# Wavelet phase with two equal overlapping column halves and a fold, reordered gate work, and a variance bank shared by ScalarE and VectorE

A Trainium2 kernel in raw Bass, reviewed for correctness before it was run.

## The reference

~~~python
import numpy as np
import jax
import jax.numpy as jnp
def _softmax(x, axis=-1):
    return jax.nn.softmax(x, axis=axis)
def _gelu(x):
    return jax.nn.gelu(x, approximate=True)
def _silu(x):
    return jax.nn.silu(x)
def _sigmoid(x):
    return jax.nn.sigmoid(x)
def _layernorm(x, axis=-1, eps=1e-5):
    m = jnp.mean(x, axis=axis, keepdims=True)
    v = jnp.var(x, axis=axis, keepdims=True)
    return (x - m) / jnp.sqrt(v + eps)
def _scatter_add(tgt, idx, src, axis=0):
    return tgt.at[idx].add(src)
def _segment_sum(src, seg, n):
    return jax.ops.segment_sum(src, seg, n)
kernel_name = 'mk_conv_seq_d1_conv_nchw64_c0af1e'
def setup_inputs(seed: int = 0):
    np.random.seed(seed)
    _w = jnp.asarray
    def _rec_inputs():
        import jax
        import jax.numpy as jnp
        _gk = jax.random.key(seed)
        x = -0.000125 + 0.9999 * jax.random.normal(jax.random.fold_in(_gk, 1), (2, 64, 512, 512), jnp.float32)
        return x
    x = _rec_inputs()
    def _L0_conv_setup():
        import jax, jax.numpy as jnp
        import numpy as np
        from jax import lax
        _REC_LO = np.array([0.23037781330885523, 0.7148465705525415, 0.6308807679295904, -0.02798376941698385, -0.18703481171888114, 0.030841381835986965, 0.032883011666982945, -0.010597401784997278], dtype=np.float32)
        _DEC_LO = _REC_LO[::-1].copy()
        _DEC_HI = (_REC_LO * np.array([-1.0, 1.0] * 4, dtype=np.float32)).copy()
        _FLEN = 8
        _K = 0.1
        _LN_EPS = 1e-05
        def _dwt_last(x):
            pad = [(0, 0)] * (x.ndim - 1) + [(_FLEN - 1, _FLEN - 1)]
            xe = jnp.pad(x, pad, mode='symmetric')[..., 1:]
            L = xe.shape[-1]
            lhs = xe.reshape(-1, 1, L)
            rhs = jnp.stack([jnp.asarray(_DEC_LO[::-1]), jnp.asarray(_DEC_HI[::-1])])[:, None, :]
            y = lax.conv_general_dilated(lhs, rhs, window_strides=(2,), padding='VALID')
            y = y.reshape(x.shape[:-1] + (2, y.shape[-1]))
            return (y[..., 0, :], y[..., 1, :])
        def _dwt_axis(x, axis):
            x = jnp.swapaxes(x, axis, -1)
            a, d = _dwt_last(x)
            return (jnp.swapaxes(a, axis, -1), jnp.swapaxes(d, axis, -1))
        key = jax.random.key(seed)
        k1, k2, k3 = jax.random.split(key, 3)
        B, C, H, W = (2, 64, 512, 512)
        x = jax.random.normal(k1, (B, C, H, W), dtype=jnp.float32)
        conv_w = jax.random.normal(k2, (C, C), dtype=jnp.float32) * (1.0 / np.sqrt(C))
        conv_b = jax.random.normal(k3, (C,), dtype=jnp.float32) * 0.01
        ln_w = jnp.ones((C,), dtype=jnp.float32)
        ln_b = jnp.zeros((C,), dtype=jnp.float32)
        return {'x': x, 'conv_w': conv_w, 'conv_b': conv_b, 'ln_w': ln_w, 'ln_b': ln_b}
    _L0_conv_all = _L0_conv_setup()
    _L0_conv_in = {k: v for k, v in _L0_conv_all.items() if k in ('conv_w', 'conv_b', 'ln_w', 'ln_b', )}
    del _L0_conv_all
    return {
        "x": x,
        "L0_conv_conv_w": _L0_conv_in["conv_w"],
        "L0_conv_conv_b": _L0_conv_in["conv_b"],
        "L0_conv_ln_w": _L0_conv_in["ln_w"],
        "L0_conv_ln_b": _L0_conv_in["ln_b"],
    }
def reference(x, L0_conv_conv_w, L0_conv_conv_b, L0_conv_ln_w, L0_conv_ln_b):
    import jax
    import jax.numpy as jnp
    def _L0_conv_ref(x, conv_w, conv_b, ln_w, ln_b):
        import jax, jax.numpy as jnp
        import numpy as np
        from jax import lax
        _REC_LO = np.array([0.23037781330885523, 0.7148465705525415, 0.6308807679295904, -0.02798376941698385, -0.18703481171888114, 0.030841381835986965, 0.032883011666982945, -0.010597401784997278], dtype=np.float32)
        _DEC_LO = _REC_LO[::-1].copy()
        _DEC_HI = (_REC_LO * np.array([-1.0, 1.0] * 4, dtype=np.float32)).copy()
        _FLEN = 8
        _K = 0.1
        _LN_EPS = 1e-05
        def _dwt_last(x):
            pad = [(0, 0)] * (x.ndim - 1) + [(_FLEN - 1, _FLEN - 1)]
            xe = jnp.pad(x, pad, mode='symmetric')[..., 1:]
            L = xe.shape[-1]
            lhs = xe.reshape(-1, 1, L)
            rhs = jnp.stack([jnp.asarray(_DEC_LO[::-1]), jnp.asarray(_DEC_HI[::-1])])[:, None, :]
            y = lax.conv_general_dilated(lhs, rhs, window_strides=(2,), padding='VALID')
            y = y.reshape(x.shape[:-1] + (2, y.shape[-1]))
            return (y[..., 0, :], y[..., 1, :])
        def _dwt_axis(x, axis):
            x = jnp.swapaxes(x, axis, -1)
            a, d = _dwt_last(x)
            return (jnp.swapaxes(a, axis, -1), jnp.swapaxes(d, axis, -1))
        B, C, H, W = x.shape
        aW, dW = _dwt_last(x)
        _, u_LH = _dwt_axis(aW, -2)
        u_HL, _ = _dwt_axis(dW, -2)
        gm = jnp.sqrt(u_LH ** 2 + u_HL ** 2 + 1e-08)
        g = 1.0 / (1.0 + gm ** 2 / _K ** 2)
        up = lambda t: jax.image.resize(t, (B, C, H, W), method='linear')
        u_k = x + up(g * u_LH) + up(g * u_HL)
        y = jnp.einsum('bchw,oc->bohw', u_k, conv_w) + conv_b[None, :, None, None]
        t = jnp.moveaxis(y, 1, -1)
        mu = jnp.mean(t, axis=-1, keepdims=True)
        var = jnp.mean((t - mu) ** 2, axis=-1, keepdims=True)
        t = (t - mu) / jnp.sqrt(var + _LN_EPS) * ln_w + ln_b
        return jnp.moveaxis(jax.nn.relu(t), -1, 1)
    def _gn(v, G=32, eps=1e-5):
        B_, C_, H_, W_ = v.shape
        g = v.reshape(B_, G, C_ // G, H_, W_)
        m = jnp.mean(g, axis=(2, 3, 4), keepdims=True)
        s = jnp.var(g, axis=(2, 3, 4), keepdims=True)
        return ((g - m) / jnp.sqrt(s + eps)).reshape(v.shape)
    def _ln_c(v, eps=1e-6):
        m = jnp.mean(v, axis=1, keepdims=True)
        s = jnp.var(v, axis=1, keepdims=True)
        return (v - m) / jnp.sqrt(s + eps)
    def _ln_t(v, eps=1e-5):
        m = jnp.mean(v, axis=-1, keepdims=True)
        s = jnp.var(v, axis=-1, keepdims=True)
        return (v - m) / jnp.sqrt(s + eps)
    def _to_tokens(v):
        B_, C_, H_, W_ = v.shape
        return v.reshape(B_, C_, H_ * W_).transpose(0, 2, 1)
    def _from_tokens(t, like):
        B_, C_, H_, W_ = like.shape
        return t.transpose(0, 2, 1).reshape(B_, C_, H_, W_)
    x = _L0_conv_ref(x, L0_conv_conv_w, L0_conv_conv_b, L0_conv_ln_w, L0_conv_ln_b)
    return x
_drawn_inputs = setup_inputs
def setup_inputs(seed=0):
    import zlib
    import numpy as np
    out = dict(_drawn_inputs(seed))
    spreads = {'L0_conv_ln_w': (1.0, 0.2), 'L0_conv_ln_b': (0.0, 0.1)}
    factors = {'L0_conv_conv_b': 5.937}
    for name, (base, spread) in spreads.items():
        noise = np.random.default_rng([zlib.crc32(name.encode()), seed]).standard_normal(out[name].shape)
        drawn = base * np.exp(spread * noise) if base else spread * noise
        out[name] = jnp.asarray(drawn.astype(out[name].dtype))
    for name, factor in factors.items():
        out[name] = (out[name] * factor).astype(out[name].dtype)
    return out
~~~

## The kernel before

This version passed the check below.

~~~python
from contextlib import ExitStack
import concourse.bass as bass
from concourse import mybir
import numpy as np
F32 = mybir.dt.float32
F32R = mybir.dt.float32r
ALU = mybir.AluOpType
ACT = mybir.ActivationFunctionType
AX = mybir.AxisListType
B, C, H, W = 2, 64, 512, 512
P = 128
NIMG = B * C
TAPS = 8
L = (H + TAPS - 1) // 2
NB = H // P
BW = P // 2 + 3
SPLIT = P
K_GATE = 0.1
LN_EPS = 1e-5
GATE_ONE = 1.0 + 1e-8 / K_GATE ** 2
MB = 88
MSTART = [0, MB, L - MB]
MPAD = L + 2
SEG = [(0, 172), (172, 170), (342, 170)]
SEGLOW = [0, 86, L - MB]
ROWS = 8
RG = ROWS // 2
TPS = B * RG
STEPS = H // ROWS
TRIPS = STEPS // 2
VB = 4
STAT = VB // 2 - 1
LAG = TPS + STAT + 2
def filter_bands():
    lo = np.array([0.23037781330885523, 0.7148465705525415, 0.6308807679295904, -0.02798376941698385,
                   -0.18703481171888114, 0.030841381835986965, 0.032883011666982945,
                   -0.010597401784997278], dtype=np.float32)
    hi = (lo * np.array([-1.0, 1.0] * 4, dtype=np.float32))[::-1]
    full = np.zeros((2, L, H), np.float32)
    for f, taps in enumerate((lo, hi)):
        for n in range(L):
            for k in range(TAPS):
                i = 2 * n - (TAPS - 2) + k
                i = -1 - i if i < 0 else 2 * H - 1 - i if i >= H else i
                full[f, n, i] += taps[k]
    bands = np.zeros((P, NB, 2, BW), np.float32)
    for q in range(NB):
        bands[:, q] = full[:, q * BW - 3 * q:q * BW - 3 * q + BW, q * P:(q + 1) * P].transpose(2, 0, 1)
    return bands
def lerp(n):
    s = (n + 0.5) * L / H - 0.5
    i = int(np.floor(s))
    f = s - i
    return i, (0.0 if i < 0 else 1.0 if i + 1 >= L else 1.0 - f), (1.0 if i < 0 else 0.0 if i + 1 >= L else f)
def column_upsampler():
    up = np.zeros((MB, W), np.float32)
    for (w0, n), low in zip(SEG, SEGLOW):
        for w in range(w0, w0 + n):
            i, a, b = lerp(w)
            for k, v in ((i, a), (i + 1, b)):
                if v:
                    up[k - low, w] = v
    return up
def row_weights():
    f = np.zeros((C, 2, H), np.float32)
    for h in range(H):
        _, a, b = lerp(h)
        f[:, 0, h], f[:, 1, h] = -a, -b
    return f.reshape(P, H)
def selectors():
    p = np.arange(P)
    parity = (p[:, None] % 2 == np.arange(2)[None]).astype(np.float32)
    mean = np.zeros((P, TPS // VB, P // VB), np.float32)
    spread = np.zeros((P, TPS, P), np.float32)
    for t in range(TPS):
        mean[p, t // VB, 2 * (t // VB) + p % 2] = 1.0 / C
        spread[P // VB * (t % VB) + 2 * (t // VB) + p % 2, t, p] = 1.0
    return parity, mean, spread
def build(nc, x, conv_wt, conv_b, ln_w, ln_b, c_bands, c_up, c_rows, c_parity, c_mean, c_spread, out):
    m_dram = nc.dram_tensor("m_scratch", (NIMG, MPAD, L), F32, kind="Internal").ap()
    x_img = x.rearrange("b c (q p) w -> (b c) p q w", p=P)
    x_step = x.rearrange("b c (s g r) w -> s b c g (r w)", g=2, r=RG)
    out_step = out.rearrange("b c (s g r) w -> s b c g (r w)", g=2, r=RG)
    with ExitStack() as ctx:
        def sb(name, shape, dt=F32):
            return ctx.enter_context(nc.sbuf_tensor(name, shape, dt))
        def sem(name):
            return ctx.enter_context(nc.semaphore(name))
        bands = sb("bands", [P, NB, 2, BW])
        up_in = sb("up_in", [MB, W])
        up_w = sb("up_w", [MB, W], F32R)
        rows_f = sb("rows_f", [P, H])
        parity = sb("parity", [P, 2])
        mean_sel = sb("mean_sel", [P, TPS // VB, P // VB])
        spread_sel = sb("spread_sel", [P, TPS, P], F32R)
        gate_one = sb("gate_one", [P, 1])
        zero_row = sb("zero_row", [P, L])
        w_t = sb("w_t", [P, C])
        w_cent = sb("w_cent", [P, C])
        w_sum = sb("w_sum", [P, 1])
        w_blk = sb("w_blk", [P, C, 2])
        b_rows = sb("b_rows", [P, C])
        b_sum = sb("b_sum", [P, 1])
        b_col = sb("b_col", [P, 1])
        b_cent = sb("b_cent", [P, 1])
        lnw_col = sb("lnw_col", [P, 1])
        lnb_col = sb("lnb_col", [P, 1])
        hl = sb("hl", [MB, 2, 3, L])
        det = sb("det", [MB, 2, 3, L])
        energy = sb("energy", [MB, 2, 3, L])
        logd = sb("logd", [MB, 3, L])
        rec = sb("rec", [MB, 2, 3, L])
        resid = sb("resid", [MB, 3, L])
        scaled = sb("scaled", [MB, 3, L])
        m_out = sb("m_out", [MB, 2, 3, L])
        x_rows = sb("x_rows", [P, 2, B, RG, W])
        m_rows = sb("m_rows", [P, 2, ROWS, B, L])
        w_rows = sb("w_rows", [P, 2, ROWS, C])
        q_hi = sb("q_hi", [MB, 2, 3, P], F32R)
        q_lo = sb("q_lo", [MB, 2, 3, P], F32R)
        y_sq = sb("y_sq", [P, 2 * VB, W])
        y = sb("y", [P, 2, B, RG, W])
        spread_in = m_rows[:].rearrange("p u r b l -> p (u r b l)")[:, 0:TPS * P].rearrange("p (t m) -> p t m", t=TPS)
        sq = y_sq[:].rearrange("p v w -> p (v w)")[0:MB, 0:2 * 3 * 2 * L].rearrange(
            "p (u k f n) -> p u k f n", u=2, k=3, f=2)
        x_in = y[:].rearrange("p u b r w -> p (u b r w)").rearrange("p (u q w) -> p u q w", u=4, q=NB)[:, 0:2]
        hfilt = x_rows[:].rearrange("p u b r w -> p (u b r w)")[:, 0:4 * NB * L].rearrange(
            "p (u q f n) -> p u q f n", u=2, q=NB, f=2)
        var = sb("var", [P, W])
        lvar = sb("lvar", [P, W])
        r_try = sb("r_try", [P, W])
        vr = sb("vr", [P, W])
        vrr = sb("vrr", [P, W])
        rstd = sb("rstd", [P, W])
        r_hi = sb("r_hi", [P, 2, W], F32R)
        r_lo = sb("r_lo", [P, 2, W], F32R)
        banks = ctx.enter_context(nc.psum_tensor("banks", [P, 8, 512], F32))
        const_in = sem("const_in")
        zero_set = sem("zero_set")
        pads_out = sem("pads_out")
        dve_chain = sem("dve_chain")
        ready = sem("ready")
        x_landed = [sem(f"x_landed{i}") for i in range(2)]
        m_stored = [sem(f"m_stored{i}") for i in range(2)]
        h_done = sem("h_done")
        h_act = sem("h_act")
        h_dve = sem("h_dve")
        w_done = sem("w_done")
        hl_done = sem("hl_done")
        sq_done = sem("sq_done")
        det_done = sem("det_done")
        energy_done = sem("energy_done")
        log_done = sem("log_done")
        rec_done = sem("rec_done")
        resid_done = sem("resid_done")
        scaled_done = sem("scaled_done")
        m_done = sem("m_done")
        xr_landed = [[sem(f"xr_landed{i}{b}") for b in range(B)] for i in range(2)]
        mr_landed = [sem(f"mr_landed{i}") for i in range(2)]
        y_stored = [[sem(f"y_stored{i}{b}") for b in range(B)] for i in range(2)]
        wr_done = sem("wr_done")
        q_done = sem("q_done")
        qhi_done = sem("qhi_done")
        q_copied = sem("q_copied")
        y_done = sem("y_done")
        ysq_done = sem("ysq_done")
        y_copied = sem("y_copied")
        v_done = sem("v_done")
        var_done = sem("var_done")
        lvar_done = sem("lvar_done")
        rtry_done = sem("rtry_done")
        vr_done = sem("vr_done")
        vrr_done = sem("vrr_done")
        rstd_done = sem("rstd_done")
        rhi_done = sem("rhi_done")
        r_done = sem("r_done")
        bc_done = sem("bc_done")
        norm_done = sem("norm_done")
        relu_done = sem("relu_done")
        NCONST = 11
        WREADY = 1
        block = ctx.enter_context(nc.Block())
        def h_bank(col_block):
            return banks[:, 2 * (col_block % 2):2 * (col_block % 2) + 2, :]
        def w_bank(row_block):
            return banks[0:MB, 4 + 2 * (row_block % 2):6 + 2 * (row_block % 2), 0:L]
        def q_bank(t):
            return banks[0:MB, t % 2, 0:3 * P].rearrange("p (s m) -> p s m", s=3)
        def y_bank(t):
            return banks[:, 2 + t % 2, :]
        def v_bank(step):
            return banks[:, 4 + step % 2, :]
        def bc_bank(t):
            return banks[:, 6 + t % 2, :]
        @block.sync
        def _(sp):
            for dst, src in ((bands[:], c_bands), (up_in[:], c_up), (rows_f[:], c_rows), (parity[:], c_parity),
                             (mean_sel[:], c_mean), (spread_in, c_spread)):
                sp.dma_start(dst, src).then_inc(const_in, 16)
            sp.dma_start(w_t[:], bass.AP(conv_wt.tensor, 0, [[C, C], [0, 2], [1, C]])).then_inc(const_in, 16)
            for col, src in ((b_col, conv_b), (lnw_col, ln_w), (lnb_col, ln_b)):
                sp.dma_start(col[:], bass.AP(src.tensor, 0, [[1, C], [0, 2], [1, 1]])).then_inc(const_in, 16)
            sp.dma_start(b_rows[:], bass.AP(conv_b.tensor, 0, [[0, P], [1, C]])).then_inc(const_in, 16)
            sp.wait_ge(zero_set, 1)
            sp.dma_start(m_dram[:, 0, :], zero_row[:]).then_inc(pads_out, 16)
            sp.dma_start(m_dram[:, MPAD - 1, :], zero_row[:]).then_inc(pads_out, 16)
            def load_image(i, u):
                sp.dma_start(x_in[:, u], x_img[i]).then_inc(x_landed[u], 16)
            load_image(0, 0)
            load_image(1, 1)
            with sp.Fori(1, NIMG // 2) as p:
                for u in range(2):
                    sp.wait_ge(h_done, 8 * p + NB * u - NB)
                    load_image(2 * p + u, u)
            def load_step(p, u, first):
                for b in range(B):
                    if not first:
                        sp.wait_ge(y_done, 2 * TPS * p + TPS * u - 2 * TPS + RG * b + RG)
                    sp.dma_start(x_rows[:, u, b].rearrange("p r w -> p (r w)"),
                                 x_step[2 * p + u, b]).then_inc(xr_landed[u][b], 16)
                if not first:
                    sp.wait_ge(q_done, 2 * TPS * p + TPS * u - TPS)
                for r in range(ROWS):
                    h2 = (2 * p + u) * (2 * ROWS) + 2 * r + 1
                    low = (h2 * L + H) // (2 * H)
                    for b in range(B):
                        src = m_dram[b * C:(b + 1) * C, bass.ds(low, 2), :]
                        sp.dma_start(m_rows[:, u, r, b, :], src).then_inc(mr_landed[u], 16)
            sp.wait_ge(pads_out, 32)
            for u in range(2):
                sp.wait_ge(m_stored[u], 3 * 16 * (NIMG // 2))
            for u in range(2):
                load_step(0, u, True)
            with sp.Fori(1, TRIPS) as p:
                for u in range(2):
                    load_step(p, u, False)
        @block.gpsimd
        def _(pool):
            def store_image(i, p, u):
                pool.wait_ge(m_done, 2 * p + u + 1)
                both = m_dram[i, 1:1 + 2 * MB, :].rearrange("(k p) w -> p k w", p=MB)
                pool.dma_start(both, m_out[:, u, 0:2, :]).then_inc(m_stored[u], 16)
                lap = 2 * MB - MSTART[2]
                cut = MB - 80
                pool.dma_start(m_dram[i, 1 + 2 * MB:1 + MSTART[2] + cut, :],
                               m_out[lap:cut, u, 2, :]).then_inc(m_stored[u], 16)
                pool.dma_start(m_dram[i, 1 + MSTART[2] + cut:1 + L, :],
                               m_out[cut:MB, u, 2, :]).then_inc(m_stored[u], 16)
            with pool.Fori(0, NIMG // 2) as p:
                for u in range(2):
                    store_image(2 * p + u, p, u)
            with pool.Fori(0, TRIPS) as p:
                for u in range(2):
                    for b in range(B):
                        pool.wait_ge(relu_done, 2 * TPS * p + TPS * u + RG * b + RG)
                        pool.dma_start(out_step[2 * p + u, b],
                                       y[:, u, b].rearrange("p r w -> p (r w)")).then_inc(y_stored[u][b], 16)
            for u in range(2):
                for b in range(B):
                    pool.wait_ge(y_stored[u][b], 16 * TRIPS)
        @block.tensor
        def _(pe):
            def h_filters(i2, u, first=False):
                pe.wait_ge(x_landed[u], 16 * i2 + 16)
                for q in range(NB):
                    if not (first and q < 2):
                        done = 8 * i2 + NB * u + q - 1
                        pe.wait_ge(h_act, done)
                        pe.wait_ge(h_dve, done)
                    o = h_bank(q)
                    low = o[:, 0, 0:2 * SPLIT].rearrange("p (f n) -> p f n", f=2)
                    high = o[:, 1, 0:2 * (L - SPLIT)].rearrange("p (f n) -> p f n", f=2)
                    def mm(dst, k, rhs, start, stop):
                        return nc.tensor.matmul(dst, x_in[:, u, k, q * P:(q + 1) * P], rhs,
                                                start=start, stop=stop, skip_group_check=True)
                    mm(low[:, :, 0:BW], 0, bands[:, 0], True, False)
                    mm(low[:, :, 64:SPLIT], 1, bands[:, 1, :, 0:64], False, True)
                    mm(high[:, :, 0:3], 1, bands[:, 1, :, 64:BW], True, False)
                    mm(high[:, :, 0:BW], 2, bands[:, 2], False, False)
                    mm(high[:, :, 64:131], 3, bands[:, 3], False, True).then_inc(h_done, 1)
            def w_filters(i2, u, first=False):
                all_copied = 8 * i2 + NB * u + NB
                pe.wait_ge(h_act, all_copied)
                pe.wait_ge(h_dve, all_copied)
                for k in range(3):
                    if not (first and k < 2):
                        done = 6 * i2 + 3 * u + k - 1
                        pe.wait_ge(hl_done, done)
                        pe.wait_ge(det_done, done)
                    o = w_bank(3 * u + k)
                    for f in range(2):
                        for q in range(NB):
                            last = nc.tensor.matmul(o[:, f, 64 * q:64 * q + BW],
                                                    hfilt[:, u, q, 1 - f, MSTART[k]:MSTART[k] + MB],
                                                    bands[:, q, f, :], start=(q == 0), stop=(q == NB - 1),
                                                    skip_group_check=True)
                    last.then_inc(w_done, 1)
            pe.wait_ge(const_in, 16 * NCONST)
            h_filters(0, 0, first=True)
            h_filters(0, 1)
            w_filters(0, 0, first=True)
            h_filters(1, 0)
            w_filters(0, 1)
            with pe.Fori(1, NIMG // 2 - 1) as p:
                h_filters(p, 1)
                w_filters(p, 0)
                h_filters(p + 1, 0)
                w_filters(p, 1)
            h_filters(NIMG // 2 - 1, 1)
            w_filters(NIMG // 2 - 1, 0)
            w_filters(NIMG // 2 - 1, 1)
            def conv_m(p, k):
                p, k = p + k // (2 * TPS), k % (2 * TPS)
                u, t = k // TPS, k % TPS
                b, r = t // RG, t % RG
                if t == 0:
                    pe.wait_ge(mr_landed[u], 16 * ROWS * B * p + 16 * ROWS * B)
                    pe.wait_ge(wr_done, 2 * p + u + 1)
                if not (isinstance(p, int) and p == 0 and k < 2):
                    pe.wait_ge(q_copied, 2 * TPS * p + k - 1)
                o = q_bank(k)
                for s in range(3):
                    cols = o[:, s, :].rearrange("p (c g) -> p g c", g=2)
                    for g in range(2):
                        last = nc.tensor.matmul(cols[:, g, :],
                                                m_rows[:, u, RG * g + r, b, SEGLOW[s]:SEGLOW[s] + MB],
                                                w_rows[:, u, RG * g + r, :], start=True, stop=True)
                last.then_inc(q_done, 1)
            def conv_x(p, k):
                u, t = k // TPS, k % TPS
                b, r = t // RG, t % RG
                if r == 0:
                    pe.wait_ge(xr_landed[u][b], 16 * p + 16)
                if not (isinstance(p, int) and p == 0 and k < 2):
                    pe.wait_ge(y_copied, 2 * TPS * p + k - 1)
                o = y_bank(k)
                nc.tensor.matmul(o, w_blk[:].rearrange("p c g -> p (c g)"), x_rows[:, u, b, r, :],
                                 start=True, stop=False, skip_group_check=True)
                pe.wait_ge(q_copied, 2 * TPS * p + k + 1)
                for s, (w0, n) in enumerate(SEG):
                    for part in (q_hi, q_lo):
                        last = nc.tensor.matmul(o[:, w0:w0 + n], part[:, k % 2, s, :], up_w[:, w0:w0 + n],
                                                start=False, stop=(s == 2 and part is q_lo), skip_group_check=True)
                last.then_inc(y_done, 1)
            def variances(p, k):
                u, v = (k % (2 * TPS)) // TPS, k % TPS // VB
                pe.wait_ge(ysq_done, 2 * TPS * p + k + VB)
                if v == 0 and not (isinstance(p, int) and p == 0):
                    pe.wait_ge(var_done, 2 * p + k // TPS - 1)
                for t in range(VB):
                    rows = slice(P // VB * t, P // VB * (t + 1))
                    last = nc.tensor.matmul(v_bank(u)[rows, :], mean_sel[:, v, :], y_sq[:, (k + t) % (2 * VB), :],
                                            start=(v == 0), stop=(v == TPS // VB - 1))
                last.then_inc(v_done, 1)
            def spread(p, k, first=False):
                u, t = (k % (2 * TPS)) // TPS, k % TPS
                if t == 0:
                    pe.wait_ge(r_done, 2 * p + k // TPS + 1)
                if not (first and k < 2):
                    pe.wait_ge(norm_done, 2 * TPS * p + k - 1)
                nc.tensor.matmul(bc_bank(k), spread_sel[:, t, :], r_hi[:, u, :], start=True, stop=False)
                nc.tensor.matmul(bc_bank(k), spread_sel[:, t, :], r_lo[:, u, :],
                                 start=False, stop=True).then_inc(bc_done, 1)
            def trip(p, first=False, last=False):
                for k in range(2 * TPS):
                    if not (last and k == 2 * TPS - 1):
                        conv_m(p, k + 1)
                    if not (first and k < LAG):
                        spread(p, k - LAG, first)
                    if k % VB == STAT and not (first and k < VB):
                        variances(p, k - STAT - VB)
                    conv_x(p, k)
            pe.wait_ge(ready, WREADY)
            for bank_user in (h_act, h_dve):
                pe.wait_ge(bank_user, NB * NIMG)
            for bank_user in (hl_done, det_done):
                pe.wait_ge(bank_user, 3 * NIMG)
            conv_m(0, 0)
            trip(0, first=True)
            with pe.Fori(1, TRIPS - 1) as p:
                trip(p)
            trip(TRIPS - 1, last=True)
            variances(TRIPS, -VB)
            for k in range(-LAG, 0):
                spread(TRIPS, k)
        @block.scalar
        def _(act):
            nc.scalar.preload_act_table_set("natural_log_exp_and_others")
            act.wait_ge(ready, WREADY)
            def copy_h(i2, u, q):
                act.wait_ge(h_done, 8 * i2 + NB * u + q + 1)
                if q == 0 and not (isinstance(i2, int) and i2 == 0):
                    act.wait_ge(w_done, 6 * i2 + 3 * u - 3)
                nc.scalar.copy(hfilt[:, u, q, :, 0:SPLIT],
                               h_bank(q)[:, 0, 0:2 * SPLIT].rearrange("p (f n) -> p f n", f=2)).then_inc(h_act, 1)
            def squares(i2, u):
                for k in range(3):
                    act.wait_ge(w_done, 6 * i2 + 3 * u + k + 1)
                    if k == 0 and not (isinstance(i2, int) and i2 == 0):
                        act.wait_ge(energy_done, 2 * i2 + u - 1)
                    o = w_bank(3 * u + k)
                    nc.scalar.activation(sq[:, u, k], o, ACT.Square, scale=1.0 / K_GATE).then_inc(sq_done, 1)
                    nc.scalar.copy(hl[:, u, k, :], o[:, 1, :]).then_inc(hl_done, 1)
            def log(i2, u):
                act.wait_ge(energy_done, 2 * i2 + u + 1)
                if not (isinstance(i2, int) and i2 == 0 and u == 0):
                    act.wait_ge(rec_done, 2 * i2 + u)
                nc.scalar.activation(logd[:], energy[:, u], ACT.Ln, bias=gate_one[0:MB, :]).then_inc(log_done, 1)
            def exp(i2, u):
                act.wait_ge(log_done, 2 * i2 + u + 1)
                if not (isinstance(i2, int) and i2 == 0):
                    act.wait_ge(m_done, 2 * i2 + u - 1)
                nc.scalar.activation(rec[:, u], logd[:], ACT.Exp, scale=-1.0).then_inc(rec_done, 1)
            def step(i2, u, before=True, after=True):
                n2, nu = i2 + u, 1 - u
                b2, bu = i2 - 1 + u, 1 - u
                for q in range(NB):
                    if after:
                        copy_h(n2, nu, q)
                    if before and q == 0:
                        log(b2, bu)
                    if before and q == 1:
                        exp(b2, bu)
                squares(i2, u)
            for q in range(NB):
                copy_h(0, 0, q)
            step(0, 0, before=False)
            step(0, 1)
            with act.Fori(1, NIMG // 2 - 1) as p:
                step(p, 0)
                step(p, 1)
            step(NIMG // 2 - 1, 0)
            step(NIMG // 2 - 1, 1, after=False)
            log(NIMG // 2 - 1, 1)
            exp(NIMG // 2 - 1, 1)
            def copy_q(p, k):
                act.wait_ge(q_done, 2 * TPS * p + k + 1)
                if not (isinstance(p, int) and p == 0 and k < 2):
                    act.wait_ge(y_done, 2 * TPS * p + k - 1)
                nc.scalar.copy(q_hi[:, k % 2], q_bank(k)).then_inc(qhi_done, 1)
            def square_y(p, k):
                u, b, r = k // TPS, k % TPS // RG, k % RG
                act.wait_ge(y_copied, 2 * TPS * p + k + 1)
                if k % VB == 0 and not (isinstance(p, int) and p == 0 and k < 2 * VB):
                    act.wait_ge(v_done, 2 * TPS // VB * p + k // VB - 1)
                nc.scalar.activation(y_sq[:, k % (2 * VB), :], y[:, u, b, r, :], ACT.Square).then_inc(ysq_done, 1)
            def first_rsqrt(n, first):
                act.wait_ge(var_done, n + 1)
                if not first:
                    act.wait_ge(rstd_done, n)
                nc.scalar.activation(lvar[:], var[:], ACT.Ln).then_inc(lvar_done, 1)
                act.wait_ge(lvar_done, n + 1)
                nc.scalar.activation(r_try[:], lvar[:], ACT.Exp, scale=-0.5).then_inc(rtry_done, 1)
            def relu(p, k):
                k %= 2 * TPS
                u, b, r = k // TPS, k % TPS // RG, k % RG
                act.wait_ge(norm_done, relu_at(p, k))
                nc.scalar.activation(y[:, u, b, r, :], y[:, u, b, r, :], ACT.Relu, scale=lnw_col[:],
                                     bias=lnb_col[:]).then_inc(relu_done, 1)
            def relu_at(p, k):
                return 2 * TPS * p + k + 1
            def trip(p, first=False, last=False):
                for k in range(2 * TPS):
                    if not (last and k == 2 * TPS - 1):
                        copy_q(p, k + 1)
                    if k % TPS == STAT and not (first and k < TPS):
                        first_rsqrt(2 * p + k // TPS - 1, first and k < 2 * TPS)
                    square_y(p, k)
                    if k >= LAG:
                        relu(p, k - LAG)
                    elif not first:
                        relu(p - 1, k - LAG + 2 * TPS)
            copy_q(0, 0)
            trip(0, first=True)
            with act.Fori(1, TRIPS - 1) as p:
                trip(p)
            trip(TRIPS - 1, last=True)
            first_rsqrt(STEPS - 1, False)
            for k in range(2 * TPS - LAG, 2 * TPS):
                relu(TRIPS - 1, k)
        @block.vector
        def _(dve):
            nc.vector.memset(zero_row[:], 0.0).then_inc(zero_set, 1)
            nc.vector.memset(gate_one[:], GATE_ONE)
            dve.wait_ge(const_in, 16 * NCONST)
            nc.vector.tensor_copy(spread_sel[:], spread_in)
            nc.vector.tensor_copy(up_w[:], up_in[:])
            nc.vector.reduce_sum(w_sum[:], w_t[:], AX.X)
            nc.vector.reduce_sum(b_sum[:], b_rows[:], AX.X).then_inc(dve_chain, 1)
            dve.wait_ge(dve_chain, 1)
            nc.vector.tensor_scalar(w_sum[:], w_sum[:], -1.0 / C, None, ALU.mult)
            nc.vector.tensor_scalar(b_sum[:], b_sum[:], -1.0 / C, None, ALU.mult).then_inc(dve_chain, 1)
            dve.wait_ge(dve_chain, 2)
            nc.vector.tensor_scalar(w_cent[:], w_t[:], w_sum[:], None, ALU.add)
            nc.vector.tensor_scalar(b_cent[:], b_col[:], b_sum[:], None, ALU.add).then_inc(dve_chain, 1)
            dve.wait_ge(dve_chain, 3)
            nc.vector.tensor_tensor(w_blk[:], w_cent[:].unsqueeze(2).to_broadcast([P, C, 2]),
                                    parity[:].unsqueeze(1).to_broadcast([P, C, 2]), ALU.mult).then_inc(ready, 1)
            def copy_h(i2, u, q):
                dve.wait_ge(h_done, 8 * i2 + NB * u + q + 1)
                if q == 0 and not (isinstance(i2, int) and i2 == 0):
                    dve.wait_ge(w_done, 6 * i2 + 3 * u - 3)
                nc.vector.tensor_copy(hfilt[:, u, q, :, SPLIT:L],
                                      h_bank(q)[:, 1, 0:2 * (L - SPLIT)].rearrange("p (f n) -> p f n", f=2)
                                      ).then_inc(h_dve, 1)
            def details(i2, u):
                for k in range(3):
                    dve.wait_ge(hl_done, 6 * i2 + 3 * u + k + 1)
                    if k == 0 and not (isinstance(i2, int) and i2 == 0):
                        dve.wait_ge(scaled_done, 2 * i2 + u - 1)
                    nc.vector.tensor_tensor(det[:, u, k, :], w_bank(3 * u + k)[:, 0, :], hl[:, u, k, :],
                                            ALU.add).then_inc(det_done, 1)
                dve.wait_ge(sq_done, 6 * i2 + 3 * u + 3)
                if not (isinstance(i2, int) and i2 == 0):
                    dve.wait_ge(resid_done, 2 * i2 + u - 1)
                nc.vector.tensor_tensor(energy[:, u], sq[:, u, :, 0, :], sq[:, u, :, 1, :],
                                        ALU.add).then_inc(energy_done, 1)
            def gate(i2, u, part):
                n = 2 * i2 + u + 1
                if part == 0:
                    dve.wait_ge(rec_done, n)
                    nc.vector.scalar_tensor_tensor(resid[:], energy[:, u], GATE_ONE, rec[:, u],
                                                   ALU.add, ALU.mult).then_inc(resid_done, 1)
                if part == 1:
                    dve.wait_ge(resid_done, n)
                    dve.wait_ge(det_done, 3 * n)
                    nc.vector.scalar_tensor_tensor(scaled[:], resid[:], -2.0, det[:, u],
                                                   ALU.add, ALU.mult).then_inc(scaled_done, 1)
                if part == 2:
                    dve.wait_ge(scaled_done, n)
                    if not (isinstance(i2, int) and i2 == 0):
                        dve.wait_ge(m_stored[u], 3 * 16 * i2)
                    nc.vector.tensor_tensor(m_out[:, u], scaled[:], rec[:, u], ALU.mult).then_inc(m_done, 1)
            def step(i2, u, before=True, after=True):
                for q in range(NB):
                    if after:
                        copy_h(i2 + u, 1 - u, q)
                    if before and q >= 1:
                        gate(i2 - 1 + u, 1 - u, q - 1)
                details(i2, u)
            for q in range(NB):
                copy_h(0, 0, q)
            step(0, 0, before=False)
            step(0, 1)
            with dve.Fori(1, NIMG // 2 - 1) as p:
                step(p, 0)
                step(p, 1)
            step(NIMG // 2 - 1, 0)
            step(NIMG // 2 - 1, 1, after=False)
            for part in range(3):
                gate(NIMG // 2 - 1, 1, part)
            def row_weights_of(p, u, first=False):
                if not first:
                    dve.wait_ge(q_done, 2 * TPS * p + TPS * u - TPS)
                f = rows_f[:, bass.ds((2 * p + u) * ROWS, ROWS)]
                nc.vector.tensor_tensor(w_rows[:, u], f.unsqueeze(2).to_broadcast([P, ROWS, C]),
                                        w_cent[:].unsqueeze(1).to_broadcast([P, ROWS, C]),
                                        ALU.mult).then_inc(wr_done, 1)
            def copy_y(p, k):
                u, b, r = k // TPS, k % TPS // RG, k % RG
                dve.wait_ge(y_done, 2 * TPS * p + k + 1)
                if r == 0 and not (isinstance(p, int) and p == 0):
                    dve.wait_ge(y_stored[u][b], 16 * p)
                nc.vector.tensor_scalar(y[:, u, b, r, :], y_bank(k), b_cent[:], None, ALU.add).then_inc(y_copied, 1)
            def split_q(p, k):
                dve.wait_ge(qhi_done, 2 * TPS * p + k + 1)
                if not (isinstance(p, int) and p == 0 and k < 2):
                    dve.wait_ge(y_done, 2 * TPS * p + k - 1)
                nc.vector.tensor_tensor(q_lo[:, k % 2], q_bank(k), q_hi[:, k % 2].bitcast(F32),
                                        ALU.subtract).then_inc(q_copied, 1)
            def read_variance(n, u, first):
                dve.wait_ge(v_done, TPS // VB * n + TPS // VB)
                if not first:
                    dve.wait_ge(vr_done, n)
                nc.vector.tensor_scalar(var[:], v_bank(u), LN_EPS, None, ALU.add).then_inc(var_done, 1)
            def finish_rsqrt(n, p2, u):
                dve.wait_ge(rtry_done, n + 1)
                nc.vector.tensor_tensor(vr[:], var[:], r_try[:], ALU.mult).then_inc(vr_done, 1)
                dve.wait_ge(vr_done, n + 1)
                nc.vector.scalar_tensor_tensor(vrr[:], vr[:], -0.5, r_try[:], ALU.mult, ALU.mult).then_inc(vrr_done, 1)
                dve.wait_ge(vrr_done, n + 1)
                nc.vector.scalar_tensor_tensor(rstd[:], vrr[:], 1.5, r_try[:], ALU.add, ALU.mult).then_inc(rstd_done, 1)
                dve.wait_ge(rstd_done, n + 1)
                if p2 is not None:
                    dve.wait_ge(bc_done, p2)
                nc.vector.tensor_copy(r_hi[:, u, :], rstd[:]).then_inc(rhi_done, 1)
                dve.wait_ge(rhi_done, n + 1)
                nc.vector.tensor_tensor(r_lo[:, u, :], rstd[:], r_hi[:, u, :].bitcast(F32),
                                        ALU.subtract).then_inc(r_done, 1)
            def normalise(p, k):
                u, b, r = k // TPS, k % TPS // RG, k % RG
                dve.wait_ge(bc_done, 2 * TPS * p + k + 1)
                nc.vector.tensor_tensor(y[:, u, b, r, :], bc_bank(k), y[:, u, b, r, :], ALU.mult).then_inc(norm_done, 1)
            def trip(p, first=False, last=False):
                for k in range(2 * TPS):
                    u = k // TPS
                    stats = k % TPS == STAT and not (first and k < TPS)
                    if not (last and k == 2 * TPS - 1):
                        split_q(p, k + 1)
                    if stats:
                        read_variance(2 * p + u - 1, 1 - u, first and u == 1)
                    copy_y(p, k)
                    if k >= LAG:
                        normalise(p, k - LAG)
                    elif not first:
                        normalise(p - 1, k - LAG + 2 * TPS)
                    if stats:
                        free = None if first else 2 * TPS * p + TPS * u - 2 * TPS
                        finish_rsqrt(2 * p + u - 1, free, 1 - u)
                    if k % TPS == STAT + 1 and not (last and u == 1):
                        row_weights_of(p + u, 1 - u, first and u == 0)
            row_weights_of(0, 0, first=True)
            split_q(0, 0)
            trip(0, first=True)
            with dve.Fori(1, TRIPS - 1) as p:
                trip(p)
            trip(TRIPS - 1, last=True)
            read_variance(STEPS - 1, 1, False)
            finish_rsqrt(STEPS - 1, 2 * TPS * TRIPS - 2 * TPS, 1)
            for k in range(2 * TPS - LAG, 2 * TPS):
                normalise(TRIPS - 1, k)
_INS = ['x', 'L0_conv_conv_w', 'L0_conv_conv_b', 'L0_conv_ln_w', 'L0_conv_ln_b']
_OUTS = [((B, C, H, W), 'float32')]
def kernel(**inputs):
    import numpy as _np
    import concourse.bacc as _bacc
    from concourse import mybir as _mybir
    from concourse.bass_utils import run_bass_kernel_spmd as _run
    nc = _bacc.Bacc("TRN2", target_bir_lowering=False, num_devices=1)
    arrays, args = {}, []
    given = [(name, inputs[name]) for name in _INS]
    given[1] = ("conv_w_transposed", _np.asarray(given[1][1]).T)
    parity, mean, spread = selectors()
    given += [("bands", filter_bands()), ("up", column_upsampler()), ("rows", row_weights()),
              ("parity", parity), ("mean", mean), ("spread", spread)]
    for name, a in given:
        a = _np.ascontiguousarray(a)
        arrays[f"in_{name}_dram"] = a
        args.append(nc.dram_tensor(f"in_{name}_dram", a.shape, _mybir.dt.from_np(a.dtype), kind="ExternalInput").ap())
    for i, (shape, dtype) in enumerate(_OUTS):
        dt = _mybir.dt.from_np(_np.dtype(dtype))
        args.append(nc.dram_tensor(f"out_{i}_dram", shape, dt, kind="ExternalOutput").ap())
    build(nc, *args)
    r = _run(nc, [arrays], core_ids=[0])
    got = tuple(r.results[0][f"out_{i}_dram"] for i in range(len(_OUTS)))
    return got[0]
~~~

## The change

The first filter now splits its 259 outputs into two equal halves of 131. Each PSUM bank takes two whole band matmuls, and a small VectorE add folds the three overlapping columns in `hfilt` before the second filter reads them. The stores of `m_out` skip the rows that belong to the unfolded duplicates. Energy and gate work is spread through the VectorE step to shorten the waits between engines. In the second phase the variance matmuls move to the front of a PE slot, and ScalarE takes `Ln` straight from the variance bank with the epsilon as bias, so the logarithm no longer waits for a VectorE copy.

~~~diff
--- before.py
+++ after.py
@@ -13,14 +13,15 @@
 TAPS = 8
 L = (H + TAPS - 1) // 2
 NB = H // P
 BW = P // 2 + 3
-SPLIT = P
+HALF = P + 3
+LAP = 2 * HALF - L
 K_GATE = 0.1
 LN_EPS = 1e-5
 GATE_ONE = 1.0 + 1e-8 / K_GATE ** 2
 MB = 88
-MSTART = [0, MB, L - MB]
+MSTART = [0, MB, 2 * HALF - MB]
 MPAD = L + 2
 SEG = [(0, 172), (172, 170), (342, 170)]
 SEGLOW = [0, 86, L - MB]
 ROWS = 8
@@ -93,8 +94,9 @@
         parity = sb("parity", [P, 2])
         mean_sel = sb("mean_sel", [P, TPS // VB, P // VB])
         spread_sel = sb("spread_sel", [P, TPS, P], F32R)
         gate_one = sb("gate_one", [P, 1])
+        ln_eps = sb("ln_eps", [P, 1])
         zero_row = sb("zero_row", [P, L])
         w_t = sb("w_t", [P, C])
         w_cent = sb("w_cent", [P, C])
         w_sum = sb("w_sum", [P, 1])
@@ -123,9 +125,9 @@
         spread_in = m_rows[:].rearrange("p u r b l -> p (u r b l)")[:, 0:TPS * P].rearrange("p (t m) -> p t m", t=TPS)
         sq = y_sq[:].rearrange("p v w -> p (v w)")[0:MB, 0:2 * 3 * 2 * L].rearrange(
             "p (u k f n) -> p u k f n", u=2, k=3, f=2)
         x_in = y[:].rearrange("p u b r w -> p (u b r w)").rearrange("p (u q w) -> p u q w", u=4, q=NB)[:, 0:2]
-        hfilt = x_rows[:].rearrange("p u b r w -> p (u b r w)")[:, 0:4 * NB * L].rearrange(
+        hfilt = x_rows[:].rearrange("p u b r w -> p (u b r w)")[:, 0:4 * NB * 2 * HALF].rearrange(
             "p (u q f n) -> p u q f n", u=2, q=NB, f=2)
         var = sb("var", [P, W])
         lvar = sb("lvar", [P, W])
         r_try = sb("r_try", [P, W])
@@ -144,8 +146,9 @@
         m_stored = [sem(f"m_stored{i}") for i in range(2)]
         h_done = sem("h_done")
         h_act = sem("h_act")
         h_dve = sem("h_dve")
+        folded = sem("folded")
         w_done = sem("w_done")
         hl_done = sem("hl_done")
         sq_done = sem("sq_done")
         det_done = sem("det_done")
@@ -180,9 +183,10 @@
         NCONST = 11
         WREADY = 1
         block = ctx.enter_context(nc.Block())
         def h_bank(col_block):
-            return banks[:, 2 * (col_block % 2):2 * (col_block % 2) + 2, :]
+            pair = banks[:, 2 * (col_block % 2):2 * (col_block % 2) + 2, 0:2 * HALF]
+            return pair.rearrange("p h (f n) -> p h f n", f=2)
         def w_bank(row_block):
             return banks[0:MB, 4 + 2 * (row_block % 2):6 + 2 * (row_block % 2), 0:L]
         def q_bank(t):
             return banks[0:MB, t % 2, 0:3 * P].rearrange("p (s m) -> p s m", s=3)
@@ -227,9 +231,9 @@
                         src = m_dram[b * C:(b + 1) * C, bass.ds(low, 2), :]
                         sp.dma_start(m_rows[:, u, r, b, :], src).then_inc(mr_landed[u], 16)
             sp.wait_ge(pads_out, 32)
             for u in range(2):
-                sp.wait_ge(m_stored[u], 3 * 16 * (NIMG // 2))
+                sp.wait_ge(m_stored[u], 4 * 16 * (NIMG // 2))
             for u in range(2):
                 load_step(0, u, True)
             with sp.Fori(1, TRIPS) as p:
                 for u in range(2):
@@ -237,16 +241,12 @@
         @block.gpsimd
         def _(pool):
             def store_image(i, p, u):
                 pool.wait_ge(m_done, 2 * p + u + 1)
-                both = m_dram[i, 1:1 + 2 * MB, :].rearrange("(k p) w -> p k w", p=MB)
-                pool.dma_start(both, m_out[:, u, 0:2, :]).then_inc(m_stored[u], 16)
-                lap = 2 * MB - MSTART[2]
-                cut = MB - 80
-                pool.dma_start(m_dram[i, 1 + 2 * MB:1 + MSTART[2] + cut, :],
-                               m_out[lap:cut, u, 2, :]).then_inc(m_stored[u], 16)
-                pool.dma_start(m_dram[i, 1 + MSTART[2] + cut:1 + L, :],
-                               m_out[cut:MB, u, 2, :]).then_inc(m_stored[u], 16)
+                for k, at, rows, n in ((0, 0, MB, 0), (1, 0, P - MB, MB),
+                                       (1, HALF - MB, L - MB - P, P), (2, 0, MB, L - MB)):
+                    pool.dma_start(m_dram[i, 1 + n:1 + n + rows, :],
+                                   m_out[at:at + rows, u, k, :]).then_inc(m_stored[u], 16)
             with pool.Fori(0, NIMG // 2) as p:
                 for u in range(2):
                     store_image(2 * p + u, p, u)
             with pool.Fori(0, TRIPS) as p:
@@ -267,22 +267,16 @@
                         done = 8 * i2 + NB * u + q - 1
                         pe.wait_ge(h_act, done)
                         pe.wait_ge(h_dve, done)
                     o = h_bank(q)
-                    low = o[:, 0, 0:2 * SPLIT].rearrange("p (f n) -> p f n", f=2)
-                    high = o[:, 1, 0:2 * (L - SPLIT)].rearrange("p (f n) -> p f n", f=2)
-                    def mm(dst, k, rhs, start, stop):
-                        return nc.tensor.matmul(dst, x_in[:, u, k, q * P:(q + 1) * P], rhs,
-                                                start=start, stop=stop, skip_group_check=True)
-                    mm(low[:, :, 0:BW], 0, bands[:, 0], True, False)
-                    mm(low[:, :, 64:SPLIT], 1, bands[:, 1, :, 0:64], False, True)
-                    mm(high[:, :, 0:3], 1, bands[:, 1, :, 64:BW], True, False)
-                    mm(high[:, :, 0:BW], 2, bands[:, 2], False, False)
-                    mm(high[:, :, 64:131], 3, bands[:, 3], False, True).then_inc(h_done, 1)
+                    for k in range(NB):
+                        n = 64 * (k % 2)
+                        last = nc.tensor.matmul(o[:, k // 2, :, n:n + BW], x_in[:, u, k, q * P:(q + 1) * P],
+                                                bands[:, k], start=(k % 2 == 0), stop=(k % 2 == 1),
+                                                skip_group_check=True)
+                    last.then_inc(h_done, 1)
             def w_filters(i2, u, first=False):
-                all_copied = 8 * i2 + NB * u + NB
-                pe.wait_ge(h_act, all_copied)
-                pe.wait_ge(h_dve, all_copied)
+                pe.wait_ge(folded, 2 * i2 + u + 1)
                 for k in range(3):
                     if not (first and k < 2):
                         done = 6 * i2 + 3 * u + k - 1
                         pe.wait_ge(hl_done, done)
@@ -362,14 +356,14 @@
                 nc.tensor.matmul(bc_bank(k), spread_sel[:, t, :], r_lo[:, u, :],
                                  start=False, stop=True).then_inc(bc_done, 1)
             def trip(p, first=False, last=False):
                 for k in range(2 * TPS):
+                    if k % VB == STAT and not (first and k < VB):
+                        variances(p, k - STAT - VB)
                     if not (last and k == 2 * TPS - 1):
                         conv_m(p, k + 1)
                     if not (first and k < LAG):
                         spread(p, k - LAG, first)
-                    if k % VB == STAT and not (first and k < VB):
-                        variances(p, k - STAT - VB)
                     conv_x(p, k)
             pe.wait_ge(ready, WREADY)
             for bank_user in (h_act, h_dve):
                 pe.wait_ge(bank_user, NB * NIMG)
@@ -390,10 +384,9 @@
             def copy_h(i2, u, q):
                 act.wait_ge(h_done, 8 * i2 + NB * u + q + 1)
                 if q == 0 and not (isinstance(i2, int) and i2 == 0):
                     act.wait_ge(w_done, 6 * i2 + 3 * u - 3)
-                nc.scalar.copy(hfilt[:, u, q, :, 0:SPLIT],
-                               h_bank(q)[:, 0, 0:2 * SPLIT].rearrange("p (f n) -> p f n", f=2)).then_inc(h_act, 1)
+                nc.scalar.copy(hfilt[:, u, q, :, 0:HALF], h_bank(q)[:, 0]).then_inc(h_act, 1)
             def squares(i2, u):
                 for k in range(3):
                     act.wait_ge(w_done, 6 * i2 + 3 * u + k + 1)
                     if k == 0 and not (isinstance(i2, int) and i2 == 0):
@@ -416,11 +409,10 @@
                 b2, bu = i2 - 1 + u, 1 - u
                 for q in range(NB):
                     if after:
                         copy_h(n2, nu, q)
-                    if before and q == 0:
+                    if before and q == 1:
                         log(b2, bu)
-                    if before and q == 1:
                         exp(b2, bu)
                 squares(i2, u)
             for q in range(NB):
                 copy_h(0, 0, q)
@@ -443,13 +435,13 @@
                 act.wait_ge(y_copied, 2 * TPS * p + k + 1)
                 if k % VB == 0 and not (isinstance(p, int) and p == 0 and k < 2 * VB):
                     act.wait_ge(v_done, 2 * TPS // VB * p + k // VB - 1)
                 nc.scalar.activation(y_sq[:, k % (2 * VB), :], y[:, u, b, r, :], ACT.Square).then_inc(ysq_done, 1)
-            def first_rsqrt(n, first):
-                act.wait_ge(var_done, n + 1)
+            def first_rsqrt(n, u, first):
+                act.wait_ge(v_done, TPS // VB * n + TPS // VB)
                 if not first:
                     act.wait_ge(rstd_done, n)
-                nc.scalar.activation(lvar[:], var[:], ACT.Ln).then_inc(lvar_done, 1)
+                nc.scalar.activation(lvar[:], v_bank(u), ACT.Ln, bias=ln_eps[:]).then_inc(lvar_done, 1)
                 act.wait_ge(lvar_done, n + 1)
                 nc.scalar.activation(r_try[:], lvar[:], ACT.Exp, scale=-0.5).then_inc(rtry_done, 1)
             def relu(p, k):
                 k %= 2 * TPS
@@ -463,9 +455,9 @@
                 for k in range(2 * TPS):
                     if not (last and k == 2 * TPS - 1):
                         copy_q(p, k + 1)
                     if k % TPS == STAT and not (first and k < TPS):
-                        first_rsqrt(2 * p + k // TPS - 1, first and k < 2 * TPS)
+                        first_rsqrt(2 * p + k // TPS - 1, 1 - k // TPS, first)
                     square_y(p, k)
                     if k >= LAG:
                         relu(p, k - LAG)
                     elif not first:
@@ -474,15 +466,16 @@
             trip(0, first=True)
             with act.Fori(1, TRIPS - 1) as p:
                 trip(p)
             trip(TRIPS - 1, last=True)
-            first_rsqrt(STEPS - 1, False)
+            first_rsqrt(STEPS - 1, 1, False)
             for k in range(2 * TPS - LAG, 2 * TPS):
                 relu(TRIPS - 1, k)
         @block.vector
         def _(dve):
             nc.vector.memset(zero_row[:], 0.0).then_inc(zero_set, 1)
             nc.vector.memset(gate_one[:], GATE_ONE)
+            nc.vector.memset(ln_eps[:], LN_EPS)
             dve.wait_ge(const_in, 16 * NCONST)
             nc.vector.tensor_copy(spread_sel[:], spread_in)
             nc.vector.tensor_copy(up_w[:], up_in[:])
             nc.vector.reduce_sum(w_sum[:], w_t[:], AX.X)
@@ -499,18 +492,21 @@
             def copy_h(i2, u, q):
                 dve.wait_ge(h_done, 8 * i2 + NB * u + q + 1)
                 if q == 0 and not (isinstance(i2, int) and i2 == 0):
                     dve.wait_ge(w_done, 6 * i2 + 3 * u - 3)
-                nc.vector.tensor_copy(hfilt[:, u, q, :, SPLIT:L],
-                                      h_bank(q)[:, 1, 0:2 * (L - SPLIT)].rearrange("p (f n) -> p f n", f=2)
-                                      ).then_inc(h_dve, 1)
-            def details(i2, u):
-                for k in range(3):
-                    dve.wait_ge(hl_done, 6 * i2 + 3 * u + k + 1)
-                    if k == 0 and not (isinstance(i2, int) and i2 == 0):
-                        dve.wait_ge(scaled_done, 2 * i2 + u - 1)
-                    nc.vector.tensor_tensor(det[:, u, k, :], w_bank(3 * u + k)[:, 0, :], hl[:, u, k, :],
-                                            ALU.add).then_inc(det_done, 1)
+                nc.vector.tensor_copy(hfilt[:, u, q, :, HALF:2 * HALF], h_bank(q)[:, 1]).then_inc(h_dve, 1)
+            def fold(i2, u):
+                dve.wait_ge(h_act, 8 * i2 + NB * u + NB)
+                dve.wait_ge(h_dve, 8 * i2 + NB * u + NB)
+                both = hfilt[:, u, :, :, HALF:HALF + LAP]
+                nc.vector.tensor_tensor(both, both, hfilt[:, u, :, :, HALF - LAP:HALF], ALU.add).then_inc(folded, 1)
+            def detail(i2, u, k):
+                dve.wait_ge(hl_done, 6 * i2 + 3 * u + k + 1)
+                if k == 0 and not (isinstance(i2, int) and i2 == 0):
+                    dve.wait_ge(scaled_done, 2 * i2 + u - 1)
+                nc.vector.tensor_tensor(det[:, u, k, :], w_bank(3 * u + k)[:, 0, :], hl[:, u, k, :],
+                                        ALU.add).then_inc(det_done, 1)
+            def energies(i2, u):
                 dve.wait_ge(sq_done, 6 * i2 + 3 * u + 3)
                 if not (isinstance(i2, int) and i2 == 0):
                     dve.wait_ge(resid_done, 2 * i2 + u - 1)
                 nc.vector.tensor_tensor(energy[:, u], sq[:, u, :, 0, :], sq[:, u, :, 1, :],
@@ -528,26 +524,36 @@
                                                    ALU.add, ALU.mult).then_inc(scaled_done, 1)
                 if part == 2:
                     dve.wait_ge(scaled_done, n)
                     if not (isinstance(i2, int) and i2 == 0):
-                        dve.wait_ge(m_stored[u], 3 * 16 * i2)
+                        dve.wait_ge(m_stored[u], 4 * 16 * i2)
                     nc.vector.tensor_tensor(m_out[:, u], scaled[:], rec[:, u], ALU.mult).then_inc(m_done, 1)
             def step(i2, u, before=True, after=True):
+                n2, b2, v = i2 + u, i2 - 1 + u, 1 - u
                 for q in range(NB):
                     if after:
-                        copy_h(i2 + u, 1 - u, q)
-                    if before and q >= 1:
-                        gate(i2 - 1 + u, 1 - u, q - 1)
-                details(i2, u)
+                        copy_h(n2, v, q)
+                    if before and q == 0:
+                        energies(b2, v)
+                    if before and q == 2:
+                        gate(b2, v, 0)
+                if after:
+                    fold(n2, v)
+                for k in range(3):
+                    if before and k < 2:
+                        gate(b2, v, k + 1)
+                    detail(i2, u, k)
             for q in range(NB):
                 copy_h(0, 0, q)
+            fold(0, 0)
             step(0, 0, before=False)
             step(0, 1)
             with dve.Fori(1, NIMG // 2 - 1) as p:
                 step(p, 0)
                 step(p, 1)
             step(NIMG // 2 - 1, 0)
             step(NIMG // 2 - 1, 1, after=False)
+            energies(NIMG // 2 - 1, 1)
             for part in range(3):
                 gate(NIMG // 2 - 1, 1, part)
             def row_weights_of(p, u, first=False):
                 if not first:
@@ -568,14 +574,15 @@
                     dve.wait_ge(y_done, 2 * TPS * p + k - 1)
                 nc.vector.tensor_tensor(q_lo[:, k % 2], q_bank(k), q_hi[:, k % 2].bitcast(F32),
                                         ALU.subtract).then_inc(q_copied, 1)
             def read_variance(n, u, first):
-                dve.wait_ge(v_done, TPS // VB * n + TPS // VB)
+                dve.wait_ge(lvar_done, n + 1)
                 if not first:
                     dve.wait_ge(vr_done, n)
                 nc.vector.tensor_scalar(var[:], v_bank(u), LN_EPS, None, ALU.add).then_inc(var_done, 1)
             def finish_rsqrt(n, p2, u):
                 dve.wait_ge(rtry_done, n + 1)
+                dve.wait_ge(var_done, n + 1)
                 nc.vector.tensor_tensor(vr[:], var[:], r_try[:], ALU.mult).then_inc(vr_done, 1)
                 dve.wait_ge(vr_done, n + 1)
                 nc.vector.scalar_tensor_tensor(vrr[:], vr[:], -0.5, r_try[:], ALU.mult, ALU.mult).then_inc(vrr_done, 1)
                 dve.wait_ge(vrr_done, n + 1)
~~~

## The check

The check is the build for the chip, then a run in the instruction-level simulator with its race detector on. The run must end, and the outputs must be finite and agree with the reference within bounds. The ways it can end:

A. it passes
B. a data race: two accesses to the same memory (SBUF, PSUM or DRAM) that nothing orders, a PSUM bank conflict among them
C. a semaphore race: a wait that different increments can meet, or an increment or clear that is not ordered with a wait and can change what the wait sees
D. deadlock or hang: instructions wait on each other for ever, whether the build finds the cycle, the simulator stops, or the run times out
E. NaN or inf turns up in an output or on the way
F. wrong values: finite, but they differ from the reference by more than the check allows
G. a read of memory that was never written or still holds another tile's data, or an access out of bounds
H. the build refuses the kernel: no space, an operand or instruction that the hardware rules do not allow, or a check of the builder such as low-precision accumulation
I. the chip stops the program with an error

## The review, before the run

**Column geometry.** Band q covers outputs 64q to 64q+66. Bank 0 of a pair gets k=0 at 0..66 and k=1 at 64..130. Bank 1 gets k=2 and k=3 at the same offsets, meaning outputs 128..258. `start=(k % 2 == 0)` clears each bank once. Columns 64..66 then accumulate and 67..130 overwrite. Each bank holds 2·131 = 262 fp32, below 512.

**Fold and stores.** `hfilt` is 262 wide, and column j ≥ 131 is output j−3. The fold adds columns 128..130 into 131..133, which are the same outputs.
- Segment starts are 0, 88 and 174, and 174+88 = 262 stays in range.
- Segment 1 rows 40..42 come from the unfolded duplicates. They were written and are finite.
- Stores cover 0..87, 88..127 (rows 0..39), 128..170 (rows 43..85) and 171..258. That is 88+40+43+88 = 259, disjoint, with the junk rows skipped.
- The view uses 4192 of the 8192 elements in `x_rows`.

**Ordering of `hfilt`.** The fold waits for `h_act` and `h_dve` at 4n+4 for image n, then increments `folded`. `w_filters` waits `folded >= 2*i2+u+1`, which covers both copies transitively. Reuse two images later waits for `w_done` at 3n−3, after every read and after the fold. The in-place add has identical input and output patterns. Its three free dims [4,2,3] fit, and the first two also merge.

**First-phase deadlock (most reordered).** PE runs h(n+1), w(n). In VectorE step n, `energies(n-1)` follows copy 0 of image n+1. ScalarE `log` and `exp` of n−1 follow its copy 1. VectorE `gate` part 0 follows copy 2.
- Copy 2 needs only copy 0 from both engines, and `exp` needs only `energies`, so no cycle forms.
- w(n) block 2 needs `detail(n,0)`, behind fold(n+1) and gate part 1. Both depend on h(n+1), which PE issued first.
- `squares(n)` needs energies(n−2), from step n−1.
- The tail runs `energies` and all gate parts for image 127.

**Buffer reuse.** `energy` is guarded by `resid_done`, which follows `rec_done` and so the log read. `hl` reuse follows `energy_done` and the `det_done` wait behind `w_done`. `resid` and `scaled` keep their order on VectorE.

**Store counts.** Four DMAs give 64 per image. `4 * 16 * i2` and the final `4 * 16 * (NIMG // 2)` = 4096 agree. The next store on a parity starts only after that wait.

**Variance bank.** This place deserves the least trust, since ScalarE and VectorE now both read `v_bank(u)`. The PSUM page of the Trainium skill says two engines reading one bank and quadrant together collide. Here `read_variance` waits `lvar_done >= n+1`, so the `Ln` has finished. PE refills the bank only after `var_done`, which follows both reads.
- The bank index is right: at k=1, n=2p−1 uses bank 1; at k=9, n=2p uses bank 0; the tail uses 1.
- `v_done >= 2n+2` matches two increments per step.
- `finish_rsqrt` gained `var_done >= n+1`, needed because `rtry_done` no longer implies it.
- `var` reuse waits `vr_done`. `lvar` and `r_try` reuse waits `rstd_done`.
- Unused variance rows are zero, so `Ln` sees epsilon. The `ln_eps` memset precedes `ready`, which ScalarE awaits.

**PE order in phase two.** `variances` at slot k waits for squares through k−2. Those need only earlier PE slots. At k=1 it needs `ysq_done >= 16p`, from the previous trip. `spread` at k=3 needs the `r_done` made in VectorE slot 1, which needs nothing from PE beyond slot 1.

**Handover and space.** `x_rows` loads wait for all of `m_stored`, which lies behind the last `w_done`. PE waits for every bank user. The extra column leaves SBUF near 201 KB per partition, which fits. The arithmetic is otherwise the same.

Chances: A 88, B 4, C 1, D 2, E 1, F 2, G 1, H 1, I 0.

Forecast: A

## The result

The version passed the check.

## An earlier try

An earlier version of this change failed with a data race:

~~~text
RaceCondition: Single-core race (core 0)
READ(var) without proper synchronization with prior op WRITE(var) which is DVE instruction #1571, but this READ is only synchronized with DVE instructions through #1569.
Prior Instruction I-3049 : DVE TensorScalarPtr wait:S[lvar_done]>=1 out=[dt.float32@var_set:[[512, 128], [1, 512]]] in=[dt.float32@banks_set+2048:[[4096, 128], [1, 512]], 0.00001] op0=AluOpType.add reverse0=False op1=AluOpType.bypass reverse1=False apply_transpose=False is_tensor_scalar_addr=False is_scalar_tensor_tensor=False is_tensor_tensor_scan=False negate_second_output=False  update:S[var_done]++1
Current Instruction I-3053 : DVE TensorTensor wait:S[rtry_done]>=1 out=[dt.float32@vr_set:[[512, 128], [1, 512]]] in=[dt.float32@var_set:[[512, 128], [1, 512]], dt.float32@r_try_set:[[512, 128], [1, 512]]] op=AluOpType.mult  update:S[vr_done]++1
~~~

From that version to this one:

~~~diff
--- before.py
+++ after.py
@@ -581,6 +581,7 @@
                 nc.vector.tensor_scalar(var[:], v_bank(u), LN_EPS, None, ALU.add).then_inc(var_done, 1)
             def finish_rsqrt(n, p2, u):
                 dve.wait_ge(rtry_done, n + 1)
+                dve.wait_ge(var_done, n + 1)
                 nc.vector.tensor_tensor(vr[:], var[:], r_try[:], ALU.mult).then_inc(vr_done, 1)
                 dve.wait_ge(vr_done, n + 1)
                 nc.vector.scalar_tensor_tensor(vrr[:], vr[:], -0.5, r_try[:], ALU.mult, ALU.mult).then_inc(vrr_done, 1)
~~~

## Why

**The variance hand-off is the place an earlier try decides.** Before the change, `var` was written, then ScalarE waited `var_done`, ran `Ln` and `Exp`, and raised `rtry_done`. VectorE's wait on `rtry_done` in `finish_rsqrt` therefore also covered its own write of `var`.

The change reverses the first link. ScalarE takes `Ln` from `v_bank(u)`, and `read_variance` writes `var` only after `dve.wait_ge(lvar_done, n + 1)`. ScalarE goes on from `lvar_done` to `Exp` without looking at `var_done`, so `rtry_done` no longer implies that `var` is written.

The earlier try kept only the `rtry_done` wait and failed with `READ(var) without proper synchronization`. The writer waits `S[lvar_done]>=1` and reads `banks_set+2048`. That is n = 0 and bank 4 (4·512 = 2048), which is `read_variance(0, 0, True)` at k = 9 of the first trip. Writer and reader are both on VectorE, and program order did not count as an ordering. Adding `dve.wait_ge(var_done, n + 1)` is the whole difference to the version that passes.

**Two readers of one variance bank.** ScalarE's `Ln` and VectorE's `tensor_scalar` both read `v_bank(u)`. The wait on `lvar_done` puts VectorE second. PE refills the bank only after `pe.wait_ge(var_done, 2 * p + k // TPS - 1)`. For k = 0 this is 2p−1 and for k = 8 it is 2p, in each case the previous step on the same bank. Because `var_done` now follows `lvar_done`, this wait covers both reads. Had `read_variance` kept its old wait on `v_done`, nothing would have separated the two reads. Not run.

**The fold.** `fold` waits for `h_act` and `h_dve` at 4n+4, so both halves of image n are in `hfilt`. PE then waits only for `folded`. Columns 128..130 are added into 131..133, which hold the same three outputs. With `MSTART[2]` = 174, the last segment covers `hfilt` columns 174..261, which are outputs 171..258. Left at L−MB = 171, that segment would have held outputs 168..255 under the row numbers of 171..258. Not run.

**Store rows and counts.** Segment 1 stores rows 0..39 and 43..85 and skips the unfolded rows 40..42. The four stores write 88+40+43+88 = 259 rows. Four DMAs of 16 give 64 per image, matched by `4 * 16 * i2` and by `4 * 16 * (NIMG // 2)`. A count left at three would let `m_out` be overwritten before all four stores of its last use were known to have landed. Not run.

**PE order in the second phase.** At slot k, PE runs `variances`, then `conv_m(p, k + 1)`. ScalarE at slot k runs `copy_q(p, k + 1)` first and `square_y(p, k)` later. `variances` waits for squares through k−2, which need only earlier PE slots. If it needed the square of k itself, PE would stand at `variances`, ahead of `conv_m(p, k + 1)`. ScalarE would stand at `copy_q(p, k + 1)`, ahead of that square, and each would wait for the other. Not run.

**First-phase order.** On VectorE, `energies(n-1)` comes after copy 0 of image n+1 and `gate` part 0 after copy 2. On ScalarE, `log` and `exp` come after copy 1. PE can issue all four blocks of image n+1 once copies 0 and 1 are made, and neither copy depends on the `exp` of image n−1.

**What is not settled.** One wait has been shown necessary, by one failing try. The other waits named here were present in both runs of the change, so their need rests on reading the code. No timing is shown, so whether the change saves time is open.

## On a chip

No chip run is shown. Collisions on the shared variance bank should not arise if the semaphores hold as coded, but the accuracy of the ScalarE table functions on silicon is open: the Trainium skill's ScalarE page gives `Exp` a 400-ULP generation budget, and here the `Ln`/`Exp` result only seeds one correction step on VectorE. This rests on that page and on the code.

## The review in hindsight

The forecast was right, and the deciding step was on the right place. The review gave the variance bank the least trust and wrote that "`finish_rsqrt` gained `var_done >= n+1`, needed because `rtry_done` no longer implies it". The earlier try shows exactly this: without that line the detector reports the read of `var`.

The review also took the other half of the reversal, that PE's existing `var_done` wait now covers ScalarE's read of the bank as well, and checked the bank index at both k = 1 and k = 9. Its row arithmetic for the fold and stores, and its count that `variances` needs squares only through k−2, agree with the code. No real flaw stands out.

## What to carry to other kernels

When a change makes one engine read a source directly instead of another engine's copy, list every later wait that relied on the old chain. A semaphore that used to imply the copy may no longer do so, and each later reader of the copy, even on the engine that wrote it, then needs its own ordering, as the wait on `var_done` gives here. A write and a later read on the same VectorE still need a wait or an explicit drain between them: the race detector refused program order alone, and the Trainium skill's VectorE page says the pipeline drain after each op does not make a same-engine read-after-write safe.
